# A change to a kernel

A Trainium2 kernel in raw Bass. Each change is traced through the code before it is run; then its result is given, and at the end why.

## The inputs

From the reference program:

~~~python
kernel_name = 'mk_gnn_resnorm_d2_gnn_r8_fe63a2'
~~~

The reference program's inputs, by name, type and shape:

~~~text
x: float32 [12500, 160]
src: int32 [200000]
dst: int32 [200000]
edge_attr_16: float32 [200000, 16]
edge_attr_4: float32 [200000, 4]
edge_attr_8: float32 [200000, 8]
node_vec1: float32 [12500, 1]
L0_gnn_Wsc0: float32 [64, 64]
L0_gnn_Wsc1: float32 [32, 32]
L0_gnn_Wl1_0: float32 [64, 64]
L0_gnn_Wl1_1: float32 [32, 32]
L0_gnn_Wfc1: float32 [8, 64]
L0_gnn_Wfc2: float32 [64, 64]
L0_gnn_Wfc3: float32 [64, 192]
L0_gnn_Wl2_s: float32 [96, 64]
L0_gnn_Wl2_v: float32 [96, 32]
L0_gnn_Wa: float32 [96, 1]
L1_gnn_W_sc0: float32 [64, 64]
L1_gnn_W_sc1: float32 [32, 32]
L1_gnn_W_l1_0: float32 [64, 64]
L1_gnn_W_l1_1: float32 [32, 32]
L1_gnn_fc_W1: float32 [16, 64]
L1_gnn_fc_W2: float32 [64, 192]
L1_gnn_W_l2_0: float32 [96, 64]
L1_gnn_W_l2_1: float32 [96, 32]
~~~

## The kernel

This version passes the check below. Parts that the changes do not touch are left out, as marked.

~~~python
from contextlib import ExitStack
import concourse.bass as bass
from concourse import mybir
F32 = mybir.dt.float32
I32 = mybir.dt.int32
ALU = mybir.AluOpType
ACT = mybir.ActivationFunctionType
AXX = mybir.AxisListType.X
P = 128
N_NODES, N_EDGES = 12500, 200000
MS, MV = 64, 32
DV, D = 3 * MV, 3 * MV + MS
DX = D - P
TILES = 8
PAIRS = TILES // 2
SLOTS = P // TILES
GROUP = TILES * P
GROUPS = -(-N_EDGES // GROUP)
UNROLL = 4
HID = GROUP // 2
WN = 2 * MS + 2 * MV
PN = 2 * P
NT = -(-N_NODES // P)
CH = 7
CHUNKS = NT // CH
QUAD = 4
QUADS = -(-CH // QUAD)
# ... lines 28 to 31 left out
ZW = D + 1
NI = 3 * TILES + 1
NB = 5
# ... lines 35 to 39 left out
PAIR = 2
BLOCKS = NT // PAIR
# ... lines 42 to 46 left out
W_N1 = 0
W_N2 = W_N1 + 2 * P
W_H1 = W_N2 + QUAD * 2 * DX
W_H2 = W_H1 + P
W_W3 = W_H2 + P
W_ZA1 = W_W3 + 2 * WN
W_ZA2 = W_ZA1 + MV + MS + 1
W_ZB = W_ZA2 + 2 * MV
W_END = W_ZB + ZW
C_SLOT, C_PMOD, C_TRASH, C_PART, C_LOWER = 0, P, P + 1, P + 2, P + 3
C_IDENT = C_LOWER + P
C_MASK = C_IDENT + P
C_END = C_MASK + 3
class Layer:
    def __init__(self, n, ea, attrs):
        self.n, self.ea, self.attrs = n, ea, attrs
# ... lines 63 to 65 left out
        self.scale = MS ** -0.5 * 96 ** -0.5 * (32 ** -0.5 if n == 0 else 10 ** -0.5 * COS)
        self.own_scale = 1.0 if n == 0 else SIN
# ... lines 68 to 89 left out
class Block:
    def __init__(self, i, slot=0, banks=(6, 6, 6)):
        self.i, self.slot, self.banks = i, slot, banks
# ... lines 93 to 101 left out
    def reused(self):
        return self.slot == 0 and (not isinstance(self.i, int) or self.i > 0)
# ... lines 104 to 123 left out
def reused(i):
    return not isinstance(i, int) or i > 0
def next_chunk(i, b):
    if isinstance(i, int) and i + b == CHUNKS - 1:
        return None
    return (i, 1) if b == 0 else (i + 2, 0)
def next_tile(i, b, j):
    if j < CH - 1:
        return i, b, j + 1
    after = next_chunk(i, b)
    return after and (*after, 0)
def chunk_cols(i, b):
    return bass.ds((i + b) * CH, CH)
def turns(deep):
    order = ["l1", "h1"] + (["l2", "h2"] if deep else []) + ["gy", "gd1", "gd2"]
    for q in range(PAIRS):
        order += [f"w{q}", f"prod{q}"]
        for t in (2 * q, 2 * q + 1):
            order += [f"{k}{t}" for k in ("spread", "drow", "prep", "prep_b", "prep_c", "prep_d", "target", "scatter",
                                          "evac", "project", "z", "combine", "zsum", "add")]
    return {n: k for k, n in enumerate(order)}, len(order)
def build(nc, dram):
    layers = [Layer(0, dram["ea8"], 8), Layer(1, dram["ea16"], 16)]
    f_dram = [nc.dram_tensor(f"f{l}", (P * NT, D), F32).ap() for l in range(2)]
    acc_dram = [nc.dram_tensor(f"acc{l}", (ROWS, ZW), F32).ap() for l in range(2)]
    x_in = dram["x"].rearrange("(p k) n -> p k n", k=NT)
    f0_v = f_dram[0].rearrange("(p k) n -> p k n", k=NT)
    base0_dram = nc.dram_tensor("base0", (P * NT, D), F32).ap()
# ... lines 152 to 157 left out
    base0_b, f1_b, out_b = blocks_of(base0_dram), blocks_of(f_dram[1]), blocks_of(dram["out"])
    with ExitStack() as ctx:
        def sb(name, shape, dt=F32):
            return ctx.enter_context(nc.sbuf_tensor(name, shape, dt))
        def sem(name):
            return ctx.enter_context(nc.semaphore(name))
        bank = [ctx.enter_context(nc.psum_tensor(f"bank{i}", [P, 512], F32)) for i in range(8)]
        aggA_ps = [bank[0], bank[2]]
        aggB_ps, hid_ps, z_ps = bank[1], bank[5], bank[7]
        w_ps = bank[3:5]
        row_ps, quad_ps = bank[3:5], [bank[0], bank[2]]
        consts = sb("consts", [P, C_END])
        wt = [sb(f"weights{l}", [P, W_END]) for l in range(2)]
        base = sb("base", [P, NT, D])
        attr = sb("attr", [P, NT])
# ... lines 173 to 176 left out
        ea = sb("ea", [P, UNROLL, HID])
        bases = sb("bases", [P, GROUPS + 1], I32)
        h1 = sb("h1", [P, HID])
        h2 = sb("h2", [P, 2, HID])
        gath = sb("gath", [P, UNROLL, TILES, D])
        gy = sb("gy", [P, TILES, DV])
        dots = sb("dots", [P, 2, TILES, MV])
# ... lines 184 to 188 left out
        carry = sb("carry", [P, UNROLL, P])
        zA1, zA2, zB = (sb(n, [P, P]) for n in ("zA1", "zA2", "zB"))
        zrow = sb("zrow", [P, ZW])
        zsum = sb("zsum", [P, UNROLL, ZW])
        earlier = sb("earlier", [P, P])
        dup = sb("dup", [P, 1])
        is_dup = sb("is_dup", [P, 1])
        to_trash = sb("to_trash", [P, 1])
        target = sb("target", [P, 1], I32)
        wide = sb("wide", [P, NB, P])
        dst_row = sb("dst_row", [P, P])
        spread = sb("spread", [P, P])
        zeros = sb("zeros", [P, 3 * ZW])
# ... lines 202 to 208 stand in the diff
        tT2 = sb("tT2", [P, PAIR, P])
        gain = sb("gain", [P, CH])
        own_gain = sb("own_gain", [P, CH])
        stats = sb("stats", [P, CH, 6])
        mv = sb("mv", [P, 2, CH, 2])
        std = sb("std", [P, 2, CH])
        rstd = sb("rstd", [P, 2, CH])
        shift = sb("shift", [P, 2, CH])
        own_in = xT1[:, :].rearrange("p a t n -> p (a t n)")[:, 0:3 * PAIR * D].rearrange("p (s j n) -> p s j n", s=3, j=PAIR)
        tail_t2 = xT1[:, :].rearrange("p a t n -> p (a t n)")[:, 3 * PAIR * D:3 * PAIR * D + 2 * PAIR * P].rearrange(
            "p (s j n) -> p s j n", s=2, j=PAIR)
        def mine(a, blk):
            return a[:, 0, PAIR * blk.slot:PAIR * blk.slot + PAIR]
        def turned1(blk):
            return xT2[:, blk.slot - 1] if blk.slot else tT1[:, :]
        def turned2(blk):
            return tail_t2[:, blk.slot - 1] if blk.slot else tT2[:, :]
        worst = sb("worst", [P, 15])
        ones = sb("ones", [P, 1])
        flag = sb("flag", [P, 1], I32)
        span = gath[:, 0:2].rearrange("p a t n -> p (a t n)")[:, 0:GROUPS * TILES]
# ... lines 230 to 239 stand in the diff
            nb[0][n] = sem(f"b0_{n}")
        es = []
        for l in range(2):
            e = {n: sem(f"e{l}_{n}") for n in (
                "l1", "h1", "l2", "h2", "w", "prods", "scattered", "evac_b", "evac", "prep", "dots",
                "projected", "z", "combined", "zsum", "stored", "tick", "done",
                "turn", "g_gathered", "added", "acc_zeroed")}
            for n in ("loaded", "ea_in", "gathered"):
                e[n] = [sem(f"e{l}_{n}{b}") for b in range(UNROLL)]
            es.append(e)
        block = ctx.enter_context(nc.Block())
        def c_(a, n):
            return consts[:, a:a + n]
# ... lines 253 to 258 left out
        def load_group(sp, L, at, b, loaded, ea_in):
            sp.dma_start(ints[:, b, :], dram["ints"][at].rearrange("a p n -> (a p) n")).then_inc(loaded, 16)
            sp.dma_start(ysb[:, b], dram["y"][at].rearrange("a p t c -> (a p) t c")).then_inc(loaded, 16)
            sp.dma_start(ea[0:2 * L.attrs, b, :], L.ea[at].rearrange("a r n -> (a r) n")).then_inc(ea_in, 16)
        def load_attr_b(sp):
            sp.dma_start(attr_b[:, :].rearrange("p (i j) -> p i j", j=PAIR),
                         dram["attr"].rearrange("p k -> (p k)").rearrange("(i p j) -> p i j", p=P, j=PAIR)).then_inc(
                             nb[0]["attr_in"], 16)
        def store_base(sp, k):
            cols = slice(k * CH, (k + 1) * CH)
            sp.dma_start(base0_v[:, cols, :], base[:, cols, :]).then_inc(nb[0]["base_out"], 16)
        def load_block(sp, l, blk):
            n = nb[l]
            if blk.reused():
                sp.wait_ge(n["variance"], blk.i)
                sp.sem_inc(s["tick"], 1)
            sp.dma_start(mine(rows_in, blk), block_rows(acc_b[l], blk)).then_inc(n[f"in{blk.slot}"], 16)
            if l == 0:
                if blk.first():
                    sp.wait_ge(n["base_out"], 16 * CHUNKS)
                sp.dma_start(own_in[:, blk.slot], block_rows(base0_b, blk)).then_inc(n[f"in{blk.slot}"], 16)
        STORE_LAG = UNROLL + 1
        def edge_sp(sp, L):
            e = es[L.n]
            def store(g):
                row = sp.value_load(bases[0:1, g.at()], min_val=0, max_val=N_NODES)
                sp.wait_ge(e["zsum"], g.times(1, 1))
                sp.sem_inc(e["tick"], 1)
                if g.has(-1):
                    sp.wait_ge(e["stored"], g.times(16, 0))
                    sp.sem_inc(e["tick"], 1)
                sp.dma_start(acc_dram[L.n][bass.ds(row, P), :], zsum[:, g.b, :]).then_inc(e["stored"], 16)
            def body(g):
                b = g.b
                if g.has(-UNROLL):
                    sp.wait_ge(e["prods"], g.times(PAIRS, -PAIRS * (UNROLL - 1)))
                    sp.sem_inc(e["tick"], 1)
                load_group(sp, L, g.at(), b, e["loaded"][b], e["ea_in"][b])
                if L.deep and g.j is None and g.c == UNROLL:
                    load_attr_b(sp)
                    sp.wait_ge(n0["base"], CHUNKS)
# ... lines 300 to 317 left out
        def edge_sp_general(sp, L):
            e = es[L.n]
            _, n = turns(L.deep)
            if L.deep:
                load_attr_b(sp)
                sp.wait_ge(n0["base"], CHUNKS)
                for k in range(CHUNKS):
                    store_base(sp, k)
            for r in range(0, ROWS, 3 * P):
                sp.dma_start(acc_dram[L.n][r:r + 3 * P, :].rearrange("(p k) n -> p (k n)", k=3),
                             zeros[:, :]).then_inc(e["acc_zeroed"], 16)
            sp.sem_inc(e["turn"], 1)
            with sp.Fori(0, GROUPS) as i:
                sp.wait_ge(e["turn"], i * n + 1)
                sp.sem_inc(e["tick"], 1)
                load_group(sp, L, bass.ds(i, 1), 0, e["loaded"][0], e["loaded"][0])
            sp.wait_ge(e["turn"], GROUPS * n + 1)
# ... lines 335 to 342 stand in the diff
                    sp.sem_inc(s["tick"], 1)
                k = chunk_cols(i, b)
                sp.dma_start(xT1[:, b], dram["xT1"][:, k, :]).then_inc(n0[f"turned_in{b}"], 16)
                sp.dma_start(xT2[:, b], dram["xT2"][:, bass.ds((i + b) * QUADS, QUADS), :]).then_inc(n0[f"turned_in{b}"], 16)
# ... lines 347 to 355 stand in the diff
            sp.wait_ge(s["memsets"], 1)
            sp.wait_ge(s["flag_set"], 1)
            for l in range(2):
                choose(sp, edge_sp, edge_sp_general, layers[l])
            sp.wait_ge(nb[1]["out"], 16 * BLOCKS)
        def gather_tile(g_out, idx, l, done):
            nc.gpsimd.indirect_dma_start(g_out, None, f_dram[l][:, :],
                                         bass.IndirectOffsetOnAxis(ap=idx, axis=0)).then_inc(done, 16)
        def edge_pool(pool, L):
            e = es[L.n]
            def body(g):
                b = g.b
                pool.wait_ge(e["loaded"][b], g.slot_count(32))
                pool.sem_inc(e["tick"], 1)
                if g.has(-UNROLL):
                    pool.wait_ge(e["prods"], g.times(PAIRS, -PAIRS * (UNROLL - 1)))
                    pool.sem_inc(e["tick"], 1)
# ... lines 373 to 375 left out
        def edge_pool_general(pool, L):
# ... lines 377 to 379 left out
            with pool.Fori(0, GROUPS) as i:
                pool.wait_ge(e["loaded"][0], i * (32 + L.ea_counts) + (32 + L.ea_counts))
                pool.sem_inc(e["tick"], 1)
                for t in range(TILES):
                    gather_tile(gath[:, 0, t, :], ints[:, 0, t:t + 1], L.n, e["g_gathered"])
                for t in range(TILES):
                    pool.wait_ge(e["turn"], i * n + (1 + at[f"add{t}"]))
                    pool.sem_inc(e["tick"], 1)
                    nc.gpsimd.indirect_dma_start(
                        acc_dram[L.n][:, :], bass.IndirectOffsetOnAxis(ap=target[:, :], axis=0),
                        zsum[:, 0, :], None, compute_op=ALU.add).then_inc(e["added"], 16)
                    pool.wait_ge(e["added"], i * (16 * TILES) + 16 * (t + 1))
                    pool.sem_inc(e["turn"], 1)
        @block.gpsimd
        def _(pool):
# ... lines 395 to 402 stand in the diff
                pool.wait_ge(n0[f"out{b}"], 16 * (CHUNKS // 2))
            choose(pool, edge_pool, edge_pool_general, layers[0])
            pool.wait_ge(nb[0]["out"], 16 * BLOCKS)
            choose(pool, edge_pool, edge_pool_general, layers[1])
        def narrow(ps, c):
            return ps.rearrange("p (t c j) -> p t c j", c=4, j=SLOTS)[:, :, c, :]
        def broad(ps, c):
            return ps[:, c * P:(c + 1) * P]
        def evacuate_b(cols):
            for rows, c in ((slice(0, DV), 2), (slice(DV, P), 3)):
                last = nc.scalar.activation(by_tile(cols, zB[rows, :]), cols(aggB_ps[rows, :], c), ACT.Copy)
            return last
        def evacuate_a(cols, bank_a):
            lo, hi = slice(0, 64), slice(64, 128)
            for out, rows, c in ((zA1[lo, :], lo, 3), (zA1[hi, :], hi, 2), (zA2[lo, :], hi, 0), (zA2[hi, :], hi, 1)):
                last = nc.scalar.activation(by_tile(cols, out), cols(bank_a[rows, :], c), ACT.Copy)
            return last
        def by_tile(cols, out):
            return out.rearrange("p (t j) -> p t j", j=SLOTS) if cols is narrow else out
        def activate(L, out, ps, fan_in):
            return nc.scalar.activation(out, ps[:, :], L.func, scale=fan_in ** -0.5)
        def block_root(act, l, blk):
            n = nb[l]
            act.wait_ge(n["variance"], blk.i + 1)
            nc.scalar.activation(mine(std, blk), mine(std, blk), ACT.Sqrt).then_inc(n["rooted"], 1)
        def block_normalize(act, l, blk):
            n, out, rows = nb[l], mine(xn, blk), mine(resid, blk)
            if blk.reused():
                if l == 0:
                    act.wait_ge(n["base"], blk.i * PAIR)
# ... lines 433 to 435 left out
            for j in range(PAIR):
                col = PAIR * blk.slot + j
                last = nc.scalar.activation(out[:, j, :], rows[:, j, :], ACT.Identity,
                                            bias=shift[:, 0, col:col + 1], scale=rstd[:, 0, col:col + 1])
            last.then_inc(n["normed"], 1)
            if l == 1:
                act.wait_ge(n["normed"], blk.i + 1)
                act.sem_inc(s["tick"], 1)
                act.dma_start(block_rows(out_b, blk), out).then_inc(n["out"], 16)
        def block_turned(act, blk):
            n, ps = nb[0], bank[blk.banks[0]]
            act.wait_ge(n["transposed"], blk.i + 1)
            nc.scalar.activation(turned2(blk)[0:DX, :, :], ps[0:DX, 2 * P:4 * P].rearrange("p (j n) -> p j n", j=PAIR), ACT.Copy)
# ... lines 449 to 455 stand in the diff
            nc.scalar.activation(out[:, j, :], ps[:, 0:D], ACT.Copy, scale=attr_b[:, blk.tile(j)]).then_inc(n["made"], 1)
            if j == PAIR - 1:
                act.wait_ge(n["made"], blk.i * PAIR + PAIR)
                act.sem_inc(s["tick"], 1)
                act.dma_start(block_rows(f1_b, blk), out).then_inc(n["out"], 16)
        def edge_act(act, L):
            e = es[L.n]
            def hidden1(g):
                act.wait_ge(e["l1"], g.times(1, 1))
                if L.deep:
# ... lines 466 to 472 left out
            def hidden2(g):
# ... lines 474 to 476 left out
                activate(L, h2[:, g.b % 2, :], hid_ps, MS).then_inc(e["h2"], 1)
# ... lines 478 to 483 left out
            def zrows(g):
# ... lines 485 to 487 left out
                nc.scalar.activation(zrow[:, :], z_ps[:, 0:ZW], ACT.Copy).then_inc(e["z"], 1)
            def zsums(g):
# ... lines 490 to 492 left out
                nc.scalar.activation(zsum[:, g.b, :], z_ps[:, 0:ZW], ACT.Copy).then_inc(e["zsum"], 1)
# ... lines 494 to 522 left out
            last, before = G(None, GROUPS - 1), Block(BLOCKS - 3)
            evac(last)
            if L.deep:
                block_turned(act, before)
            zrows(last)
            if L.deep:
                block_scaled(act, before, 0)
            zsums(last)
# ... lines 531 to 542 left out
        def edge_act_general(act, L):
            e = es[L.n]
            at, n = turns(L.deep)
            with act.Fori(0, GROUPS) as i:
# ... lines 547 to 550 left out
                if L.deep:
                    turn("h2")
                    activate(L, h2[:, 0, :], hid_ps, MS).then_inc(e["turn"], 1)
                for t in range(TILES):
# ... lines 555 to 558 left out
                    nc.scalar.activation(zrow[:, :], z_ps[:, 0:ZW], ACT.Copy).then_inc(e["turn"], 1)
                    turn(f"zsum{t}")
                    nc.scalar.activation(zsum[:, 0, :], z_ps[:, 0:ZW], ACT.Copy).then_inc(e["turn"], 1)
# ... lines 562 to 565 left out
                    block_turned(act, blk)
                    for j in range(PAIR):
                        block_scaled(act, blk, j)
            all_blocks(act, one)
        def scaled_rows(act):
            def body(i, b):
                if reused(i):
                    act.wait_ge(n0[f"out{b}"], i * 8)
                    act.wait_ge(n0["base"], i + (b - 1))
                    act.sem_inc(s["tick"], 1)
# ... lines 576 to 597 stand in the diff
            for l in range(2):
                choose(act, edge_act, edge_act_general, layers[l])
        def mm(out, lhsT, rhs, start=True, stop=True):
            return nc.tensor.matmul(out, lhsT, rhs, start=start, stop=stop)
        def project(L):
            w = wt[L.n]
            mm(z_ps[:, 0:ZW], zB[:, :], w[:, W_ZB:W_END], True, False)
            mm(z_ps[:, 2 * MV:ZW], zA1[:, :], w[:, W_ZA1:W_ZA2], False, False)
            return mm(z_ps[:, 0:2 * MV], zA2[:, :], w[:, W_ZA2:W_ZB], False, True)
        def weights_mm(L, out, h, q):
            return mm(out[:, 0:2 * WN], h[:, q * P:(q + 1) * P], wt[L.n][:, W_W3:W_ZA1])
        def first_hidden(L, b):
            return mm(hid_ps[:, :], wt[L.n][0:EA_ROWS, W_H1:W_H2], ea[0:EA_ROWS, b, :])
        def block_turn(pe, blk):
            n, ps, rows = nb[0], bank[blk.banks[0]], mine(xn, blk)
            pe.wait_ge(n["normed"], blk.i + 1)
            if blk.reused():
                pe.wait_ge(n["made"], blk.i * PAIR)
                pe.wait_ge(n["base"], blk.i * PAIR)
            for j in range(PAIR):
                nc.tensor.transpose(ps[0:DX, (2 + j) * P:(3 + j) * P], rows[:, j, 0:DX], c_(C_IDENT, P))
                last = nc.tensor.transpose(ps[:, j * P:(j + 1) * P], rows[:, j, DX:D], c_(C_IDENT, P))
            last.then_inc(n["transposed"], 1)
        def block_mm(pe, blk, j):
            n, ps, w = nb[0], bank[blk.banks[1 + j]][:, 0:2 * D].rearrange("p (a n) -> p a n", a=2), wt[1]
            if j == 0:
                pe.wait_ge(n["turned"], blk.i + 1)
            elif blk.banks[1] == blk.banks[2]:
                pe.wait_ge(n["made"], blk.i * PAIR + 1)
                pe.wait_ge(n["base"], blk.i * PAIR + 1)
            mm(ps[:, :, 0:DX], turned2(blk)[0:DX, j, :], w[0:DX, W_N2:W_N2 + 2 * DX].rearrange("p (a n) -> p a n", a=2))
            mm(ps[:, :, DX:D], turned1(blk)[:, j, :],
               w[:, W_N1:W_N2].rearrange("p (a n) -> p a n", a=2)).then_inc(n["psum"], 1)
        def edge_pe(pe, L):
# ... lines 632 to 637 left out
            def hidden2(g):
                pe.wait_ge(e["h1"], g.times(1, 1))
                mm(hid_ps[:, :], wt[L.n][:, W_H2:W_W3], h1[:, :]).then_inc(e["l2"], 1)
# ... lines 641 to 646 left out
            def scatter(g, q):
# ... lines 648 to 654 left out
                for h in range(2):
# ... lines 656 to 659 left out
                    last = mm(aggB_ps[:, o], prod[:, q % 2, h, P:PN], blocks[:, SLOTS:NB * SLOTS])
                last.then_inc(e["scattered"], 1)
# ... lines 662 to 666 left out
            def combine(g):
                pe.wait_ge(e["z"], g.times(1, 1))
                last = mm(z_ps[:, 0:ZW], place[:, g.b, :], zrow[:, :], True, not g.has(-1))
                if g.has(-1):
                    last = mm(z_ps[:, 0:ZW], carry[:, g.b, :], zsum[:, (g.b - 1) % UNROLL, :], False, True)
                last.then_inc(e["combined"], 1)
# ... lines 673 to 702 left out
            last, before = G(None, GROUPS - 1), Block(BLOCKS - 3)
            if L.deep:
                block_turn(pe, before)
            projection(last)
            if L.deep:
                block_mm(pe, before, 0)
            combine(last)
# ... lines 710 to 716 left out
        def edge_pe_general(pe, L):
            e = es[L.n]
            at, n = turns(L.deep)
            with pe.Fori(0, GROUPS) as i:
# ... lines 721 to 723 left out
                pe.sem_inc(e["tick"], 1)
                turn("l1")
                first_hidden(L, 0).then_inc(e["turn"], 1)
                if L.deep:
                    turn("l2")
                    mm(hid_ps[:, :], wt[L.n][:, W_H2:W_W3], h1[:, :]).then_inc(e["turn"], 1)
# ... lines 730 to 739 left out
                        mm(aggB_ps[:, :], prod[:, 0, h, P:PN], blocks[:, P:NB * P]).then_inc(e["turn"], 1)
                        turn(f"project{t}")
                        project(L).then_inc(e["turn"], 1)
                        turn(f"combine{t}")
                        mm(z_ps[:, 0:ZW], place[:, 0, :], zrow[:, :]).then_inc(e["turn"], 1)
            def one(blk):
                block_turn(pe, blk)
                for j in range(PAIR):
                    block_mm(pe, blk, j)
            if L.deep:
# ... lines 750 to 756 stand in the diff
                for j in range(CH):
                    tile = b * CH + j
                    if j % QUAD == 0:
# ... lines 760 to 771 stand in the diff
            pe.wait_ge(s["weights_scaled"], 2)
            choose(pe, edge_pe, edge_pe_general, layers[0])
            pe.wait_ge(nb[0]["made"], PAIR * BLOCKS)
            pe.wait_ge(nb[0]["base"], PAIR * BLOCKS)
            choose(pe, edge_pe, edge_pe_general, layers[1])
        def vector_times_y(rows, y):
            return nc.vector.tensor_tensor(
                gy[:, :, :].rearrange("p t (c u) -> p t c u", c=3), rows[:, :, 0:DV].rearrange("p t (c u) -> p t c u", c=3),
                y[:, :, 0:3].unsqueeze(3).to_broadcast([P, TILES, 3, MV]), ALU.mult)
        def sum_xy(out):
            return nc.vector.tensor_tensor(out, gy[:, :, 0:MV], gy[:, :, MV:2 * MV], ALU.add)
        def sum_z(out):
            return nc.vector.tensor_tensor(out, out, gy[:, :, 2 * MV:DV], ALU.add)
        def pair_products(out, w, rows, dot):
            w3 = w[:, 0:2 * WN].rearrange("p (h n) -> p h n", h=2)
            nc.vector.tensor_tensor(out[:, :, 0:P].rearrange("p h (k u) -> p h k u", k=2),
                                    w3[:, :, 0:P].rearrange("p h (k u) -> p h k u", k=2),
                                    rows[:, :, DV:D].unsqueeze(2).to_broadcast([P, 2, 2, MS]), ALU.mult)
            nc.vector.tensor_tensor(out[:, :, P:P + DV].rearrange("p h (c u) -> p h c u", c=3),
                                    w3[:, :, P:P + MV].unsqueeze(2).to_broadcast([P, 2, 3, MV]),
                                    rows[:, :, 0:DV].rearrange("p h (c u) -> p h c u", c=3), ALU.mult)
            return nc.vector.tensor_tensor(out[:, :, P + DV:PN], w3[:, :, P + MV:WN], dot, ALU.mult)
        SUM_STEPS = 6
        def block_step(dve, l, blk, k):
            dve.wait_ge(nb[l]["step"], blk.i * SUM_STEPS + k)
        def block_sums(dve, l, blk):
            n, rows, out = nb[l], mine(rows_in, blk), mine(resid, blk)
            cols = slice(PAIR * blk.slot, PAIR * blk.slot + PAIR)
            if l == 0 and blk.first():
                dve.wait_ge(n["attr_in"], 16)
                nc.vector.tensor_tensor(attr_sq[:, :], attr_b[:, :], attr_b[:, :], ALU.mult).then_inc(n["squared"], 1)
                dve.wait_ge(n["squared"], 1)
            dve.wait_ge(n[f"in{blk.slot}"], blk.loads * (32 if l == 0 else 16))
            if blk.reused():
                dve.wait_ge(n["normed"], blk.i)
            if l == 0:
                nc.vector.tensor_tensor(gain[:, cols].unsqueeze(2), attr_sq[:, blk.tiles()].unsqueeze(2),
                                        rows[:, :, D:ZW], ALU.mult).then_inc(n["step"], 1)
# ... lines 810 to 812 left out
            for j in range(PAIR):
                own = (own_in[:, blk.slot, j, :] if l == 0 else
                       base[:, blk.tile(j), :].rearrange("p a n -> p (a n)"))
                nc.vector.scalar_tensor_tensor(out=out[:, j, :], in0=rows[:, j, 0:D],
                                               scalar=gain[:, PAIR * blk.slot + j:PAIR * blk.slot + j + 1],
                                               in1=own, op0=ALU.mult, op1=ALU.add).then_inc(n["step"], 1)
        def block_moments(dve, l, blk):
            n, rows = nb[l], mine(resid, blk)
            for j in range(PAIR):
                block_step(dve, l, blk, 2 + j)
                nc.vector.bn_stats(stats[:, PAIR * blk.slot + j, :], rows[:, j, :]).then_inc(n["step"], 1)
            block_step(dve, l, blk, 5)
            dve.sem_inc(s["tick"], 1)
            for j in range(PAIR):
                last = nc.vector.bn_aggr(mv[:, 0, PAIR * blk.slot + j, :], stats[:, PAIR * blk.slot + j, :])
            last.then_inc(n["step"], 1)
            block_step(dve, l, blk, 6)
            nc.vector.tensor_scalar(mine(std, blk).unsqueeze(2), mine(mv, blk)[:, :, 1:2], EPS, None,
                                    ALU.add).then_inc(n["variance"], 1)
        def block_invert(dve, l, blk):
            n = nb[l]
# ... lines 834 to 836 left out
            nc.vector.scalar_tensor_tensor(out=mine(shift, blk).unsqueeze(2), in0=mine(mv, blk)[:, :, 0:1], scalar=-1.0,
                                           in1=mine(rstd, blk).unsqueeze(2), op0=ALU.mult,
                                           op1=ALU.mult).then_inc(n["shifted"], 1)
        def block_base(dve, blk, j):
            n, ps = nb[0], bank[blk.banks[1 + j]]
            col = PAIR * blk.slot + j
            if j == 0:
                nc.vector.tensor_copy(own_gain[:, PAIR * blk.slot:PAIR * blk.slot + PAIR],
                                      attr_b[:, blk.tiles()]).then_inc(n["gains"], 1)
                dve.wait_ge(n["gains"], blk.i + 1)
            dve.wait_ge(n["psum"], blk.i * PAIR + (j + 1))
            nc.vector.scalar_tensor_tensor(out=base[:, blk.tile(j), :].rearrange("p a n -> p (a n)"), in0=ps[:, D:2 * D],
                                           scalar=own_gain[:, col:col + 1], in1=mine(xn, blk)[:, j, :], op0=ALU.mult,
                                           op1=ALU.add).then_inc(n["base"], 1)
# ... lines 851 to 945 left out
        def edge_dve_general(dve, L):
            e = es[L.n]
            at, n = turns(L.deep)
            with dve.Fori(0, GROUPS) as i:
# ... lines 950 to 960 left out
                for q in range(PAIRS):
                    turn(f"prod{q}")
                    done(pair_products(prod[:, 0], w_ps[0], gath[:, 0, 2 * q:2 * q + 2, :], dots[:, 0, 2 * q:2 * q + 2, :]))
                    for t in (2 * q, 2 * q + 1):
                        dst = ints[:, 0, TILES + t:TILES + t + 1]
                        turn(f"spread{t}")
                        done(nc.vector.tensor_copy(spread[:, :], dst.to_broadcast([P, P])))
# ... lines 968 to 971 left out
                        for c in range(4):
                            nc.vector.tensor_scalar(wide[:, c, :], c_(C_IDENT, P), ysb[:, 0, t, c:c + 1], None, ALU.mult)
# ... lines 974 to 977 left out
                        done(nc.vector.tensor_tensor_reduce(
                            out=earlier[:, :], in0=place[:, 0, :], in1=c_(C_LOWER, P), scale=1.0, scalar=0.0,
                            op0=ALU.mult, op1=ALU.add, accum_out=dup[:, :]))
                        turn(f"prep_d{t}")
                        done(nc.vector.tensor_scalar(is_dup[:, :], dup[:, :], 0.5, None, ALU.is_gt))
                        turn(f"target{t}")
                        done(nc.vector.scalar_tensor_tensor(
                            out=target[:, :], in0=to_trash[:, :], scalar=is_dup[:, 0:1],
                            in1=slot_col[:, :], op0=ALU.mult, op1=ALU.add))
            def one(blk):
                block_sums(dve, L.n, blk)
                block_moments(dve, L.n, blk)
                block_invert(dve, L.n, blk)
                if L.deep:
# ... lines 992 to 998 stand in the diff
                ins.then_inc(s["span_step"], 1)
                dve.wait_ge(s["span_step"], count[0])
            def per_group(ap):
                return ap.rearrange("p (g t) -> p g t", t=TILES)
            def of_groups(lo):
                return bases[:, lo:lo + GROUPS].unsqueeze(2).to_broadcast([P, GROUPS, TILES])
            def extreme(k, ap, op):
# ... lines 1006 to 1020 stand in the diff
                out=span[:, 0:last_block].unsqueeze(2), in0=c_(C_SLOT, last_block).unsqueeze(2), scalar=float(PAIR * P),
                in1=ready, op0=ALU.mult, op1=ALU.subtract))
            link(extreme(12, span[:, 0:last_block], ALU.max))
            nc.vector.tensor_scalar(worst[:, 13:14], worst[:, 12:13], 0.5 - PAIR * P, None, ALU.is_gt)
            for a, lim, op in ((0, SLOTS - 0.5, ALU.is_gt), (1, -0.5, ALU.is_lt), (2, 0.5, ALU.is_gt),
# ... lines 1026 to 1060 stand in the diff
            for l in range(2):
                choose(dve, edge_dve, edge_dve_general, layers[l])
def kernel(**inputs):
    import numpy as np
    import concourse.bacc as bacc
    from concourse.bass_utils import run_bass_kernel_spmd as run
    arr = {k: np.asarray(v) for k, v in inputs.items()}
    pad = GROUPS * GROUP - N_EDGES
    x = np.pad(np.concatenate([arr["x"][:, MS:].reshape(-1, MV, 3).transpose(0, 2, 1).reshape(-1, DV),
                               arr["x"][:, :MS]], 1), ((0, P * NT - N_NODES), (0, 0)))
    attr = np.pad(arr["node_vec1"], ((0, P * NT - N_NODES), (0, 0))).reshape(P, NT)
    turned = x.reshape(P, NT, D).transpose(2, 1, 0)
    quads = np.pad(turned[:DX].reshape(DX, CHUNKS, CH, P), ((0, 0), (0, 0), (0, QUADS * QUAD - CH), (0, 0)))
    quads = quads.reshape(DX, CHUNKS * QUADS, QUAD, P).transpose(2, 0, 1, 3).reshape(P, -1, P)
# ... lines 1075 to 1079 left out
    ends = np.zeros(1, dst.dtype), np.full(1, N_NODES, dst.dtype)
    bases = np.broadcast_to(np.concatenate([ends[0], dst[1:, 0, 0], ends[1]]), (P, GROUPS + 1))
# ... lines 1082 to 1087 left out
    consts = np.zeros((P, C_END), np.float32)
    consts[:, C_SLOT:C_SLOT + P] = p
    consts[:, C_PMOD] = p % SLOTS
    consts[:, C_TRASH] = TRASH + p
    consts[:, C_PART] = p
    consts[:, C_LOWER:C_LOWER + P] = p[:, None] > p[None, :]
    consts[:, C_IDENT:C_MASK] = np.eye(P)
    consts[:, C_MASK:C_END] = np.repeat(W_PARTS, P // len(W_PARTS))[:, None] == np.arange(3)
    def weights(l, l1_s, l1_v, sc_s, sc_v, h, w3, l2_s, l2_v, a):
        w = np.zeros((P, W_END), arr["x"].dtype)
        def put(r, c, block):
            w[r:r + block.shape[0], c:c + block.shape[1]] = block
        for k, (ws, wv) in enumerate(((l1_s, l1_v), (sc_s, sc_v))):
            for v in range(2):
                put(MV * v, W_N1 + k * P + MV * v, wv)
            put(2 * MV, W_N1 + k * P + 2 * MV, ws)
            for q in range(QUAD):
                put(MV * q, W_N2 + (2 * q + k) * DX, wv)
        for half in range(2):
            for block in range(len(W_PARTS) if l == 0 else 1):
                put(h[0].shape[0] * (2 * block + half), W_H1 + MS * half, h[0])
            if len(h) > 1:
                put(MS * half, W_H2 + MS * half, h[1])
            put(MS * half, W_W3 + WN * half, w3)
            put(MS * half, W_ZA2 + MV * half, l2_v[:MS])
        put(MS, W_ZA1, l2_v[:MS])
        put(0, W_ZA1 + MV, l2_s[:MS])
        for v in range(3):
            put(MV * v, W_ZB + MV * v, l2_v[MS:])
        put(DV, W_ZB + DV, l2_s[MS:])
        if a is not None:
            put(0, W_ZA1 + MV + MS, a[:MS])
            put(DV, W_ZB + D, a[MS:])
        return w
    g = lambda l, n: arr[f"L{l}_gnn_{n}"]
    arrays = {
        "x": x, "attr": attr, "xT1": turned[DX:D], "xT2": quads, "ints": ints, "y": y, "bases": bases,
        "dst_all": dst.transpose(2, 0, 1).reshape(P, -1), "first_all": first.transpose(1, 0, 2).reshape(P, -1),
        "ea8": hidden_in(arr["edge_attr_8"]), "ea16": hidden_in(arr["edge_attr_16"]), "consts": consts,
        "w0": weights(0, g(0, "Wl1_0"), g(0, "Wl1_1"), g(0, "Wsc0"), g(0, "Wsc1"), [g(0, "Wfc1"), g(0, "Wfc2")],
                      g(0, "Wfc3"), g(0, "Wl2_s"), g(0, "Wl2_v"), g(0, "Wa")),
        "w1": weights(1, g(1, "W_l1_0"), g(1, "W_l1_1"), g(1, "W_sc0"), g(1, "W_sc1"), [g(1, "fc_W1")],
# ... lines 1130 to 1133 left out
    dram = {k[3:]: nc.dram_tensor(k, v.shape, mybir.dt.from_np(v.dtype), kind="ExternalInput").ap()
            for k, v in arrays.items()}
    dram["out"] = nc.dram_tensor("out_x", (P * NT, D), F32, kind="ExternalOutput").ap()
    build(nc, dram)
    got = run(nc, [arrays], core_ids=[0]).results[0]["out_x"][:N_NODES]
    return np.concatenate([got[:, DV:], got[:, :DV].reshape(-1, 3, MV).transpose(0, 2, 1).reshape(-1, DV)], 1)
~~~

## The check

Each version is built for the chip and then run in the instruction-level simulator with its race detector on. The run must end, and the outputs must be finite and agree with the reference within bounds. A version can fail by a data race, a semaphore race, a deadlock, NaN or inf, wrong values, a read of memory that it has not written, or a refusal by the build. The simulator fills memory that was never written with NaN and refuses most reads of bytes that still belong to an earlier tile.

## Change 1, to the kernel above

~~~diff
--- before.py
+++ after.py
@@ -202,7 +202,7 @@
         xT1 = sb("xT1", [P, 2, CH, P])
         xT2 = sb("xT2", [P, 2, QUADS, P])
         rows_in = sb("rows_in", [P, 2, CH, ZW])
-        two = sb("two", [P, 2, CH, 2, D])
+        two = sb("two", [P, 2, 2, CH, D])
         resid = sb("resid", [P, 2, CH, D])
         xn = sb("xn", [P, 2, CH, D])
         tT1 = sb("tT1", [P, PAIR, P])
@@ -230,10 +230,10 @@
         dst_all = gath[:, 2:4].rearrange("p a t n -> p (a t n)")[:, 0:GROUPS * TILES].bitcast(I32)
         first_all = resid[:, :].rearrange("p a t n -> p (a t n)")[:, 0:GROUPS * TILES].bitcast(I32)
         s = {n: sem(n) for n in (
-            "consts_in", "bases_in", "attr_in", "memsets", "weights_in0", "weights_in1", "weights_scaled", "dst_in",
+            "consts_in", "bases_in", "attr_in", "memsets", "weights_in0", "edge_weights_in0", "weights_in1", "weights_scaled", "dst_in",
             "span_step", "span_sum", "flag_set", "tick")}
         n0 = {n: sem(f"n0_{n}") for n in (
-            "in0", "in1", "turned_in0", "turned_in1", "psum", "made", "base", "out0", "out1")}
+            "in0", "in1", "turned_in0", "turned_in1", "psum", "made", "quads", "base", "out0", "out1")}
         nb = [{n: sem(f"b{l}_{n}") for n in (
             "in0", "in1", "in2", "step", "variance", "rooted", "inverted", "shifted", "normed", "out")} for l in range(2)]
         for n in ("attr_in", "squared", "base_out", "gains", "transposed", "turned", "psum", "made", "base"):
@@ -335,8 +335,7 @@
             all_blocks(sp, lambda blk: load_block(sp, L.n, blk))
         @block.sync
         def _(sp):
-            sp.dma_start(consts[:, :], dram["consts"]).then_inc(s["consts_in"], 16)
-            sp.dma_start(wt[0][:, :], dram["w0"]).then_inc(s["weights_in0"], 16)
+            sp.dma_start(wt[0][:, 0:W_H1], dram["w0"][:, 0:W_H1]).then_inc(s["weights_in0"], 16)
             def load0(i, b):
                 if reused(i):
                     sp.wait_ge(n0["psum"], i * CH + (b - 1) * CH)
@@ -347,9 +346,12 @@
                 if reused(i):
                     sp.wait_ge(n0["base"], i + (b - 1))
                     sp.sem_inc(s["tick"], 1)
-                sp.dma_start(rows_in[:, b, :, 0:D], x_in[:, k, :]).then_inc(n0[f"in{b}"], 16)
+                sp.dma_start(xn[:, b], x_in[:, k, :]).then_inc(n0[f"in{b}"], 16)
             for c in range(4):
                 load0(c - c % 2, c % 2)
+                if c == 1:
+                    sp.dma_start(consts[:, :], dram["consts"]).then_inc(s["consts_in"], 16)
+                    sp.dma_start(wt[0][:, W_H1:W_END], dram["w0"][:, W_H1:W_END]).then_inc(s["edge_weights_in0"], 16)
             with sp.Fori(2, CHUNKS // 2) as j:
                 for b in range(2):
                     load0(j * 2, b)
@@ -395,8 +397,8 @@
             def base_rows(i, b):
                 pool.wait_ge(n0[f"in{b}"], i * 8 + 16)
                 pool.wait_ge(n0["made"], i * CH + (b + 1) * CH)
-                nc.gpsimd.tensor_tensor(base[:, chunk_cols(i, b), :], two[:, b, :, 1, :], rows_in[:, b, :, 0:D],
-                                        ALU.add).then_inc(n0["base"], 1)
+                pool.wait_ge(n0["quads"], i * QUADS + (b + 1) * QUADS)
+                nc.gpsimd.tensor_tensor(base[:, chunk_cols(i, b), :], two[:, b, 1], xn[:, b], ALU.add).then_inc(n0["base"], 1)
             chunks(pool, base_rows)
             pool.wait_ge(s["flag_set"], 1)
             for b in range(2):
@@ -449,7 +451,7 @@
             nc.scalar.activation(turned1(blk), ps[:, 0:2 * P].rearrange("p (j n) -> p j n", j=PAIR),
                                  ACT.Copy).then_inc(n["turned"], 1)
         def block_scaled(act, blk, j):
-            n, ps, out = nb[0], bank[blk.banks[1 + j]], two[:, 0, blk.slot]
+            n, ps, out = nb[0], bank[blk.banks[1 + j]], two[:, 0, 0, PAIR * blk.slot:PAIR * blk.slot + PAIR]
             if j == 0 and blk.reused():
                 act.wait_ge(n["out"], blk.i * 16)
             act.wait_ge(n["base"], blk.i * PAIR + (j + 1))
@@ -576,22 +578,22 @@
                 for j in range(CH):
                     tile = b * CH + j
                     act.wait_ge(n0["psum"], i * CH + (tile + 1))
-                    attribute = attr[:, bass.ds((i + b) * CH + j, 1)]
-                    of_vx = quad_ps[j // QUAD][:, j % QUAD * 2 * DX:(j % QUAD + 1) * 2 * DX]
-                    nc.scalar.activation(two[:, b, j, :, 0:DX], of_vx.rearrange("p (a n) -> p a n", a=2), ACT.Copy, scale=attribute)
-                    nc.scalar.activation(two[:, b, j, :, DX:D], row_ps[tile % 2][:, 0:2 * P].rearrange("p (a n) -> p a n", a=2),
-                                         ACT.Copy, scale=attribute).then_inc(n0["made"], 1)
+                    nc.scalar.activation(two[:, b, :, j, DX:D], row_ps[tile % 2][:, 0:2 * P].rearrange("p (a n) -> p a n", a=2),
+                                         ACT.Copy, scale=attr[:, bass.ds((i + b) * CH + j, 1)]).then_inc(n0["made"], 1)
                 act.wait_ge(n0["made"], i * CH + (b + 1) * CH)
                 act.sem_inc(s["tick"], 1)
-                act.dma_start(f0_v[:, chunk_cols(i, b), :], two[:, b, :, 0, :]).then_inc(n0[f"out{b}"], 16)
+                act.wait_ge(n0["quads"], i * QUADS + (b + 1) * QUADS)
+                act.sem_inc(s["tick"], 1)
+                act.dma_start(f0_v[:, chunk_cols(i, b), :], two[:, b, 0]).then_inc(n0[f"out{b}"], 16)
+                if isinstance(i, int) and i == 0 and b == 1:
+                    act.dma_start(dst_all, dram["dst_all"]).then_inc(s["dst_in"], 16)
+                    act.dma_start(first_all, dram["first_all"]).then_inc(s["dst_in"], 16)
+                    act.dma_start(bases[:, :], dram["bases"]).then_inc(s["bases_in"], 16)
+                    act.dma_start(wt[1][:, :], dram["w1"]).then_inc(s["weights_in1"], 16)
             chunks(act, body)
         @block.scalar
         def _(act):
             act.dma_start(attr[:, :], dram["attr"]).then_inc(s["attr_in"], 16)
-            act.dma_start(dst_all, dram["dst_all"]).then_inc(s["dst_in"], 16)
-            act.dma_start(first_all, dram["first_all"]).then_inc(s["dst_in"], 16)
-            act.dma_start(bases[:, :], dram["bases"]).then_inc(s["bases_in"], 16)
-            act.dma_start(wt[1][:, :], dram["w1"]).then_inc(s["weights_in1"], 16)
             act.wait_ge(s["attr_in"], 16)
             scaled_rows(act)
             act.wait_ge(s["flag_set"], 1)
@@ -750,7 +752,6 @@
                 all_blocks(pe, one)
         @block.tensor
         def _(pe):
-            pe.wait_ge(s["consts_in"], 16)
             pe.wait_ge(s["weights_scaled"], 1)
             def chunk0(i, b):
                 pe.wait_ge(n0[f"turned_in{b}"], i * 16 + 32)
@@ -760,12 +761,13 @@
                         q = j // QUAD
                         cols = min(QUAD, CH - j) * 2 * DX
                         if reused(i) or b > 0:
-                            pe.wait_ge(n0["made"], i * CH + (b * CH - CH + min(CH, (q + 1) * QUAD)))
+                            pe.wait_ge(n0["quads"], i * QUADS + (b * QUADS - QUADS + q + 1))
                         mm(quad_ps[q][:, 0:cols], xT2[:, b, q, :], wt[0][:, W_N2:W_N2 + cols])
                     if reused(i) or tile >= 2:
                         pe.wait_ge(n0["made"], i * CH + (tile - 1))
                     mm(row_ps[tile % 2][:, 0:2 * P], xT1[:, b, j, :], wt[0][:, W_N1:W_N2]).then_inc(n0["psum"], 1)
             chunks(pe, chunk0)
+            pe.wait_ge(s["consts_in"], 16)
             pe.wait_ge(s["span_step"], SPAN_STEPS)
             mm(z_ps[0:1, 0:1], worst[:, 14:15], ones[:, 0:1]).then_inc(s["span_sum"], 1)
             pe.wait_ge(s["flag_set"], 1)
@@ -992,7 +994,48 @@
                     for j in range(PAIR):
                         block_base(dve, blk, j)
             all_blocks(dve, one)
-        def look_at_dst(dve):
+        def scale_node_weights(L):
+            w, own_s, own_v = wt[L.n], MS ** -0.5, MV ** -0.5
+            for f, c in ((1.0, 0), (L.own_scale, 1)):
+                a = W_N1 + c * P
+                nc.vector.tensor_scalar(w[:, a:a + 2 * MV], w[:, a:a + 2 * MV], own_v * f, None, ALU.mult)
+                nc.vector.tensor_scalar(w[:, a + 2 * MV:a + P], w[:, a + 2 * MV:a + P], own_s * f, None, ALU.mult)
+                of_vx = w[:, W_N2:W_H1].rearrange("p (q a n) -> p q a n", q=QUAD, a=2)[:, :, c, :]
+                last = nc.vector.tensor_scalar(of_vx, of_vx, own_v * f, None, ALU.mult)
+            return last
+        def scale_edge_weights(L):
+            w = wt[L.n]
+            nc.vector.tensor_scalar(w[:, W_ZA1:W_ZB], w[:, W_ZA1:W_ZB], L.scale, None, ALU.mult)
+            nc.vector.tensor_scalar(w[0:DV, W_ZB:W_END], w[0:DV, W_ZB:W_END], L.scale, None, ALU.mult)
+            return nc.vector.tensor_scalar(w[DV:P, W_ZB:W_END], w[DV:P, W_ZB:W_END], L.scale * 3 ** -0.5, None, ALU.mult)
+        def scaled_quads(dve, c):
+            b = c % 2
+            if c >= 2:
+                dve.wait_ge(n0[f"out{b}"], c // 2 * 16)
+                dve.wait_ge(n0["base"], c - 1)
+            for q in range(QUADS):
+                lo, n = q * QUAD, min(QUAD, CH - q * QUAD)
+                dve.wait_ge(n0["psum"], c * CH + lo + 1)
+                attributes = attr[:, c * CH + lo:c * CH + lo + n].unsqueeze(1).unsqueeze(3).to_broadcast([P, 2, n, DX])
+                nc.vector.tensor_tensor(two[:, b, :, lo:lo + n, 0:DX],
+                                        quad_ps[q][:, 0:n * 2 * DX].rearrange("p (t a n) -> p a t n", t=n, a=2),
+                                        attributes, ALU.mult).then_inc(n0["quads"], 1)
+        @block.vector
+        def _(dve):
+            dve.wait_ge(s["weights_in0"], 16)
+            scale_node_weights(layers[0]).then_inc(s["weights_scaled"], 1)
+            dve.wait_ge(s["attr_in"], 16)
+            scaled_quads(dve, 0)
+            scaled_quads(dve, 1)
+            dve.wait_ge(s["edge_weights_in0"], 16)
+            scale_edge_weights(layers[0])
+            nc.vector.memset(zeros[:, :], 0.0)
+            nc.vector.memset(ones[:, :], 1.0)
+            nc.vector.memset(tT2[:, :, :], 0.0)
+            scaled_quads(dve, 2)
+            nc.vector.memset(carry[:, :, :], 0.0)
+            nc.vector.memset(ea[:, :, :], 0.0).then_inc(s["memsets"], 1)
+            scaled_quads(dve, 3)
             count = [0]
             def link(ins):
                 count[0] += 1
@@ -1006,15 +1049,22 @@
                 return nc.vector.tensor_reduce(worst[:, k:k + 1], ap, AXX, op)
             dve.wait_ge(s["dst_in"], 32)
             dve.wait_ge(s["bases_in"], 16)
+            dve.wait_ge(s["consts_in"], 16)
             link(nc.vector.tensor_tensor(span, dst_all, first_all, ALU.subtract))
+            scaled_quads(dve, 4)
             extreme(0, span, ALU.max)
             link(extreme(1, span, ALU.min))
+            scaled_quads(dve, 5)
             link(nc.vector.tensor_tensor(per_group(span), per_group(dst_all), of_groups(1), ALU.subtract))
+            scaled_quads(dve, 6)
             link(extreme(2, span, ALU.max))
+            scaled_quads(dve, 7)
             link(nc.vector.tensor_tensor(per_group(span), per_group(dst_all), of_groups(0), ALU.subtract))
+            scaled_quads(dve, 8)
             link(extreme(3, span, ALU.min))
             link(nc.vector.tensor_tensor(span[:, 0:GROUPS], bases[:, 1:GROUPS + 1], bases[:, 0:GROUPS], ALU.subtract))
             link(extreme(4, span[:, 0:GROUPS], ALU.max))
+            scaled_quads(dve, 9)
             last_block = BLOCKS - 2
             ready = bases[:, UNROLL:UNROLL * (last_block + 1)].rearrange("p (i c) -> p i c", c=UNROLL)[:, :, READY - UNROLL:READY - UNROLL + 1]
             link(nc.vector.scalar_tensor_tensor(
@@ -1026,35 +1076,18 @@
                                (3, -0.5, ALU.is_lt)):
                 nc.vector.tensor_scalar(worst[:, 5 + a:6 + a], worst[:, a:a + 1], lim, None, op)
             link(nc.vector.tensor_scalar(worst[:, 9:10], worst[:, 4:5], P - 0.5, None, ALU.is_gt))
+            scaled_quads(dve, 10)
             link(nc.vector.tensor_tensor(worst[:, 5:7], worst[:, 5:7], worst[:, 7:9], ALU.add))
             link(nc.vector.tensor_tensor(worst[:, 10:11], worst[:, 5:6], worst[:, 6:7], ALU.add))
             link(nc.vector.tensor_tensor(worst[:, 11:12], worst[:, 10:11], worst[:, 9:10], ALU.add))
             link(nc.vector.tensor_tensor(worst[:, 14:15], worst[:, 11:12], worst[:, 13:14], ALU.add))
             assert count[0] == SPAN_STEPS
-        @block.vector
-        def _(dve):
-            for L in layers:
-                dve.wait_ge(s[f"weights_in{L.n}"], 16)
-                w, own_s, own_v = wt[L.n], MS ** -0.5, MV ** -0.5
-                for f, c in ((1.0, 0), (L.own_scale, 1)):
-                    a = W_N1 + c * P
-                    nc.vector.tensor_scalar(w[:, a:a + 2 * MV], w[:, a:a + 2 * MV], own_v * f, None, ALU.mult)
-                    nc.vector.tensor_scalar(w[:, a + 2 * MV:a + P], w[:, a + 2 * MV:a + P], own_s * f, None, ALU.mult)
-                    of_vx = w[:, W_N2:W_H1].rearrange("p (q a n) -> p q a n", q=QUAD, a=2)[:, :, c, :]
-                    last = nc.vector.tensor_scalar(of_vx, of_vx, own_v * f, None, ALU.mult)
-                if L.n == 0:
-                    last.then_inc(s["weights_scaled"], 1)
-                nc.vector.tensor_scalar(w[:, W_ZA1:W_ZB], w[:, W_ZA1:W_ZB], L.scale, None, ALU.mult)
-                nc.vector.tensor_scalar(w[0:DV, W_ZB:W_END], w[0:DV, W_ZB:W_END], L.scale, None, ALU.mult)
-                last = nc.vector.tensor_scalar(w[DV:P, W_ZB:W_END], w[DV:P, W_ZB:W_END], L.scale * 3 ** -0.5, None, ALU.mult)
-            last.then_inc(s["weights_scaled"], 1)
-            nc.vector.memset(zeros[:, :], 0.0)
-            nc.vector.memset(ones[:, :], 1.0)
-            nc.vector.memset(tT2[:, :, :], 0.0)
-            nc.vector.memset(carry[:, :, :], 0.0)
-            nc.vector.memset(ea[:, :, :], 0.0).then_inc(s["memsets"], 1)
-            dve.wait_ge(s["consts_in"], 16)
-            look_at_dst(dve)
+            scaled_quads(dve, 11)
+            dve.wait_ge(s["weights_in1"], 16)
+            scale_node_weights(layers[1])
+            scale_edge_weights(layers[1]).then_inc(s["weights_scaled"], 1)
+            scaled_quads(dve, 12)
+            scaled_quads(dve, 13)
             dve.wait_ge(s["span_sum"], 1)
             nc.vector.tensor_scalar(flag[0:1, :], z_ps[0:1, 0:1], 0.5, None, ALU.is_lt).then_inc(s["flag_set"], 1)
             dve.wait_ge(s["flag_set"], 1)
~~~

### Trace

1. Hunks in order.
 - `two` goes from `[P, 2, CH, 2, D]` to `[P, 2, 2, CH, D]`, same bytes.
 - Semaphores `edge_weights_in0` and `quads` are added.
 - SP loads `wt[0]` in two column parts. `consts` and the second part follow chunk 1's loads. `x` now lands in `xn[:, b]`, not `rows_in`.
 - Pool's `base_rows` reads `two[:, b, 1]` and `xn[:, b]` and also waits on `quads`.
 - `block_scaled` writes `two[:, 0, 0, PAIR*slot:+PAIR]`.
 - ACT keeps only the `DX:D` columns (banks 3, 4), and four of its loads move to after chunk 1.
 - PE guards banks 0 and 2 by `quads`, and its `consts_in` wait moves later.
 - DVE gets the weight helpers and `scaled_quads`, woven among the memsets and span steps.

2. Constants: NT = 98, CH = 7, CHUNKS = 14, QUADS = 2, D = 160, DX = 32, W_H1 = 256 + 256 = 512, GROUPS = 196. `scaled_quads` is called with 0, 1, 2, ..., 13, each once, so `quads` ends at 28.

3. Are the operands of `scaled_quads` legal? For q = 0, n = 4: out `two[:, b, :, 0:4, 0:DX]` is [P, 2, 4, 32] with steps 1120, 160, 1. The input is 256 columns of bank 0 as `(t a n) -> a t n`, steps 32, 64, 1. `attributes` is [P, 1, 4, 1] broadcast to [P, 2, 4, 32]. Each has three free dimensions, which the Trainium skill (DVE scalar operands page) gives as the tensor-tensor layout, and only one tensor input is in PSUM. For q = 1, n = 3 and columns 0:192 match PE's `cols` of 3·64. The old code took slice `j % QUAD * 2 * DX` as `(a n)`, so t is j and a is the matrix. Both quads cover j = 0..6. The values agree.

4. Can DVE read a quad before PE writes it? It waits `psum >= c*CH + lo + 1`. Chunk 0, q 0 needs 1; chunk 5, q 1 needs 40; chunk 13, q 1 needs 96. The increment sits on the row matmul of j = lo, issued after the quad matmul. The Trainium skill (TensorE page) states that matmuls complete in program order, so the quad is complete.

5. Can PE overwrite a quad still being read? PE waits `i*QUADS + (b*QUADS - QUADS + q + 1)`, which is 2(c-1)+q+1. Chunk 1 waits 1 and 2; chunk 6 waits 11 and 12; chunk 13 waits 25 and 26. DVE reaches 2(c-1)+q+1 exactly on finishing quad q of chunk c-1. While DVE reads bank 0, PE may write bank 2, 3 or 4, and ACT reads only 3 or 4. No bank is shared at once. The row banks keep `made >= i*CH + (tile - 1)`, which still rides on ACT's row read.

6. Reuse of `two[:, b]`. DVE for c >= 2 waits `out{b} >= c//2*16` and `base >= c-1`. Chunk 2: 16 and 1; chunk 7: 48 and 6; chunk 13: 96 and 12. Those are the store and Pool read of chunk c-2. ACT's waits `i*8` and `i + (b - 1)` give the same numbers. ACT writes columns 32:160 and DVE 0:32 of each row, so the bytes are disjoint. The store and Pool both wait for `made` at 7(c+1) and `quads` at 2(c+1), covering both writers. Each `out{b}` has one DMA in flight, since ACT waits for the last before writing more.

7. `xn` as landing buffer. SP waits `base >= i + (b - 1)` before refilling, so Pool has finished with c-2; Pool waits `in{b} >= i*8 + 16`. Shapes are [P, 7, 160] on both sides. Might the later ACT write in `block_normalize` race with Pool's last read? The deep edge path waits `n0["base"] >= CHUNKS` ahead of the base stores. The first block load waits `base_out >= 16 * CHUNKS`, then `in{slot}` leads to DVE and `variance` to ACT. That chain orders them. `first_all` lies in `resid`, a different tensor, so the new landing place does not touch it.

8. Weights. `scale_node_weights` stays within columns 0:512, loaded under `weights_in0`. `scale_edge_weights` touches columns from W_ZA1, loaded under `edge_weights_in0`, which DVE waits for. The in-place regions within each helper are disjoint. The unscaled W_H1.. columns of `wt[0]` are first used by PE after `weights_scaled >= 2`, whose increment follows DVE's wait on that load. The skill gives VectorE a strict FIFO queue, so the earlier scaling is behind that increment. `weights_in1` is waited for before `wt[1]` is scaled.

9. Could the new order deadlock? DVE's first waits are `weights_in0` and `attr_in`, both issued without a prior wait. Quads 0 and 1 need PE chunks 0 and 1; those need `weights_scaled` 1, already given, and quads from chunk 0. The edge weights and `consts` are issued by SP before `load0(2, 0)`, hence before any of SP's waits. Quad chunk 2 needs `out0` 16 and `base` 1, which depend only on chunk 0. Before chunk 4, DVE waits `dst_in` 32 and `bases_in` 16; ACT issues them after chunk 1's store, which needs `quads` 4. ACT can reach it.

10. The `isinstance(i, int) and i == 0 and b == 1` test depends on `chunks`, which is left out. `reused` and `next_chunk` distinguish integer indices, so a peeled first pair is what the printed lines show. If it were not peeled, `dst_in` would never arrive; `i + (b - 1)` and `reused(i)` are written for a peeled start, so this closes as far as it can.

11. Late chunks. PE finishes chunk 13 on `quads` 26, from DVE's call 12. DVE reaches it after the last span link and after `weights_in1`, neither of which needs PE's tail. Call 13 needs `out1` 96 and `base` 12. Then PE runs the `worst` matmul, and DVE waits `span_sum`. No cycle appears.

12. Span steps. Each `link` waits for its own increment, so a quad call in between harms nothing; `worst`, `span` and `bases` are not touched by it. `consts_in` is waited for by DVE before C_SLOT is read. PE uses `ones` after `span_step`, which follows its memset. `ea` is memset before `memsets`, and SP waits for that before loading edges.

13. Do the edge phases reuse banks 0 and 2 too early, given `weights_scaled` 2 now precedes calls 12 and 13? PE also waits `flag_set`, which DVE gives after call 13. Bank 0 is safe. Banks 3 and 4 are written by edge work downstream of `h1`, which ACT produces after its node rows.

14. `block_scaled`: slots 0..2 give columns 0:2, 2:4, 4:6 of 7, shape [P, 2, 160], matching `out[:, j, :]`. The old stores from `two` were waited for by Pool (112 on each `out{b}`) before any gather, and blocks depend on gathered edges. Semaphores grow by two, to about 120 of the 256 on the core, of which some are reserved.

15. Weighing: no fault found. The riskiest new access is DVE writing `two[:, b, :, lo:lo + n, 0:DX]` beside ACT, Pool and the store; `dve.wait_ge(n0["base"], c - 1)` with the `out{b}` wait closes it, and the added `quads` waits close the readers. The remaining doubt is the unseen `chunks` peeling. The forecast is that the version passes.

Verdict before the run: it passes the check (chance of passing: 88 in 100).

### Result

The version passed the check. It also gave the right result on a Trainium2 chip.

## Why change 1 passed

A near version failed with a semaphore race:

~~~text
SemaphoreRace: SP (I-60) increments semaphore 104:weights_in0 from 16 to 32 and is not ordered after DVE (I-6606)'s wait for it >= 16, which can be met by SP (I-52) (incremented it to 16) and also by this update: on hardware the wait may pass after either.
~~~

From that version to this one:

~~~diff
--- before.py
+++ after.py
@@ -231,5 +231,5 @@
         first_all = resid[:, :].rearrange("p a t n -> p (a t n)")[:, 0:GROUPS * TILES].bitcast(I32)
         s = {n: sem(n) for n in (
-            "consts_in", "bases_in", "attr_in", "memsets", "weights_in0", "weights_in1", "weights_scaled", "dst_in",
+            "consts_in", "bases_in", "attr_in", "memsets", "weights_in0", "edge_weights_in0", "weights_in1", "weights_scaled", "dst_in",
             "span_step", "span_sum", "flag_set", "tick")}
         n0 = {n: sem(f"n0_{n}") for n in (
@@ -352,5 +352,5 @@
                 if c == 1:
                     sp.dma_start(consts[:, :], dram["consts"]).then_inc(s["consts_in"], 16)
-                    sp.dma_start(wt[0][:, W_H1:W_END], dram["w0"][:, W_H1:W_END]).then_inc(s["weights_in0"], 16)
+                    sp.dma_start(wt[0][:, W_H1:W_END], dram["w0"][:, W_H1:W_END]).then_inc(s["edge_weights_in0"], 16)
             with sp.Fori(2, CHUNKS // 2) as j:
                 for b in range(2):
@@ -1028,5 +1028,5 @@
             scaled_quads(dve, 0)
             scaled_quads(dve, 1)
-            dve.wait_ge(s["weights_in0"], 32)
+            dve.wait_ge(s["edge_weights_in0"], 16)
             scale_edge_weights(layers[0])
             nc.vector.memset(zeros[:, :], 0.0)
~~~

The easiest place to break was the split load of `wt[0]`. SP now issues `wt[0][:, 0:W_H1]` first and `wt[0][:, W_H1:W_END]` after chunk 1's loads, with no wait of its own between them, and DVE starts on the first part after `dve.wait_ge(s["weights_in0"], 16)`. In this version only the first DMA increments `weights_in0`. The second increments `edge_weights_in0`, and DVE waits for that before `scale_edge_weights(layers[0])`. Each wait can therefore be met by one DMA only.

The near version put both DMAs on `weights_in0` and waited for 16, then 32. The message names this pair: SP (I-60) raises it from 16 to 32 and is not ordered after DVE (I-6606)'s wait for 16, which SP (I-52) is meant to meet. The deciding rule comes from the message: a wait must not be satisfiable by a later, unordered increment. The Trainium skill's DMA page gives the mechanism: up to 16 engines finish independently, so with two DMAs in flight on one semaphore the later one's early increments can fill the count. DVE could then scale columns below `W_H1` that have not landed (on a chip, not run).

The trace in hindsight. The forecast was right. Step 8 decided it for the weights: it pairs columns 0:512 with `weights_in0` and the later columns with `edge_weights_in0`, "which DVE waits for". It did not say why one shared semaphore would fail, and step 15 ranked the `two` write as riskier. Recounted and true: `psum` 40 and 96, PE's `quads` 25 and 26, `out{b}` 96 with `base` 12, and 120 semaphores. Step 10 rested on the left-out `chunks`; the pass settles that the four moved ACT loads are issued. The pass also settles that the build accepts the three-dimensional operands of step 3.

To carry over. When a change splits one DMA load into two that may be in flight together, and a consumer waits for the first alone, check that each part has its own semaphore, since a rising threshold on a shared one can be met by the later part's increments.
